# A change to a kernel

A Trainium2 kernel in Tile. Each change is traced through the code before it is run; then its result is given, and at the end why.

## The inputs

From the reference program:

~~~python
kernel_name = 'mk_conv_preact_d2_conv_nhwc192_2ff76a'
~~~

The reference program's inputs, by name, type and shape:

~~~text
x: float32 [4, 64, 64, 192]
L0_conv_in_proj_weight: float32 [768, 192]
L0_conv_out_proj_weight: float32 [192, 384]
L0_conv_x_proj_weight: float32 [4, 44, 384]
L0_conv_dt_projs_weight: float32 [4, 384, 12]
L0_conv_dt_projs_bias: float32 [4, 384]
L0_conv_A_logs: float32 [1536, 16]
L0_conv_Ds: float32 [1536]
L0_conv_out_norm_weight: float32 [384]
L0_conv_out_norm_bias: float32 [384]
L1_conv_W_in: float32 [192, 768]
L1_conv_conv_w: float32 [384, 1, 3, 3]
L1_conv_conv_b: float32 [384]
L1_conv_W_x: float32 [384, 44]
L1_conv_W_dt: float32 [12, 384]
L1_conv_b_dt: float32 [384]
L1_conv_A_log: float32 [384, 16]
L1_conv_D_param: float32 [384]
L1_conv_W_out: float32 [384, 192]
L1_conv_gamma: float32 [384]
L1_conv_beta: float32 [384]
~~~

## The kernel

This version passes the check below. Parts that the changes do not touch are left out, as marked.

~~~python
import math
from contextlib import ExitStack
import numpy as np
import concourse.bass as bass
import concourse.tile as tile
from concourse import mybir
from concourse._compat import with_exitstack
F32 = mybir.dt.float32
AF = mybir.ActivationFunctionType
ALU = mybir.AluOpType
NB, HW, CH = 4, 64, 192
L = HW * HW
DI, NS, DR, KD = 384, 16, 12, 4
ND = DI // 128
# ... lines 15 to 18 left out
NXD = DR + 2 * NS
# ... lines 20 to 22 left out
LN_1E12 = math.log(1e12)
# ... lines 24 to 30 left out
class Layer:
    def __init__(self, tc, ctx, consts, second, w, scratch, alive=None):
# ... lines 33 to 48 left out
        self.A = load("A_log", [128, self.n_xp, ND, NS])
# ... lines 50 to 79 left out
    def project(self, src):
        nc, tc, second = self.tc.nc, self.tc, self.second
        with ExitStack() as ctx:
# ... lines 83 to 88 left out
            xT = px.tile([CB, NC2, L], F32, name="xT")
# ... lines 90 to 113 left out
            nc.scalar.activation(rs, rs, AF.Sqrt, bias=self.gn_eps[:CB])
# ... lines 115 to 130 left out
            if second:
                pd, pc = pool("dg", 2), pool("pad", 2)
                rows = LC // HW
                for e in range(ND):
# ... lines 135 to 144 left out
                    for t in range(NCH):
# ... lines 146 to 155 left out
                        nc.scalar.activation(self.u[:, e, t * LC : (t + 1) * LC], cp, AF.Silu, bias=self.cb[:, e : e + 1])
# ... lines 157 to 165 left out
    def scans(self):
        nc, tc, second = self.tc.nc, self.tc, self.second
        with ExitStack() as ctx:
# ... lines 169 to 191 left out
            def prepare(k, c, first):
# ... lines 193 to 198 left out
                xd = pv.tile([NXD, LC], F32, name="xd")
                nc.scalar.copy(xd, xp)
                rows = self.bc_pool.tile([2 * NS, LC], F32, name="rows")
# ... lines 202 to 205 left out
                for d in range(ND):
                    dp = ps_d.tile([128, LC], F32, name="dp")
                    nc.tensor.matmul(
                        dp, self.w_dt[:, ws, d * 128 : (d + 1) * 128], xd[0:DR, :], start=True, stop=True
                    )
                    bias = self.b_dt[:, ws, d : d + 1]
                    nc.scalar.activation(dt[:, d, :], dp, AF.Relu, bias=bias)
                    nc.scalar.activation(e[:, d, :], dp, AF.Abs, bias=bias)
                nc.scalar.activation(e, e, AF.Exp, scale=-1.0)
                nc.scalar.activation(w, e, AF.Identity, bias=self.one)
# ... lines 216 to 222 left out
                if second:
                    cum = w
                    for d in range(ND):
                        nc.vector.tensor_tensor_scan(
# ... lines 227 to 231 left out
                            ALU.add,
# ... lines 233 to 249 left out
            for at, (k, c, first) in enumerate(items):
# ... lines 251 to 253 left out
                for g in range(NS // NG):
                    bct = pb.tile([128, NG, 2, LC], F32, name="bct")
# ... lines 256 to 266 left out
                    if second:
                        for i in range(NG):
                            n = g * NG + i
                            for d in range(ND):
                                nc.scalar.activation(
# ... lines 272 to 274 left out
                                    bias=self.ln_q,
# ... lines 276 to 282 left out
                    for i in range(NG):
                        for d in range(ND):
                            nc.vector.tensor_tensor_scan(
# ... lines 286 to 290 left out
                                ALU.add,
# ... lines 292 to 295 left out
                    for i in range(NG):
                        for d in range(ND):
                            nc.tensor.matmul(
# ... lines 299 to 302 left out
                                stop=(g == NS // NG - 1 and i == NG - 1),
# ... lines 304 to 306 left out
                for d in range(ND):
                    to = view(self.y[:, d, :], k, c)
                    if k == 0 and not short:
                        nc.vector.scalar_tensor_tensor(
                            to, view(self.u[:, d, :], k, c), self.dsum[:, d : d + 1], fold(yp[d]), ALU.mult, ALU.add
# ... lines 312 to 314 left out
    def finish(self, src, dst):
        nc, tc = self.tc.nc, self.tc
        with ExitStack() as ctx:
# ... lines 318 to 324 left out
            for t in range(NCH):
# ... lines 326 to 342 left out
                nc.scalar.activation(rs, var, AF.Sqrt, bias=self.ln_eps)
                nc.vector.reciprocal(rs, rs)
                nc.vector.tensor_mul(dif, dif, bc(rs, 1, ND))
                for d in range(ND):
                    nc.vector.tensor_scalar(
                        dif[:, d, :], dif[:, d, :], self.gamma[:, d : d + 1], self.beta[:, d : d + 1], ALU.mult, ALU.add
# ... lines 349 to 363 left out
class FirstLayer:
    def __init__(self, tc, ctx, consts, w, gate, dram):
# ... lines 366 to 379 left out
        self.A = load("A_log", [128, KD, ND, NS])
# ... lines 381 to 394 left out
    def run(self, srcs, dsts):
        with self.tc.tile_pool(name="xT", bufs=1) as px:
            self.xT = px.tile([CB, NC2, L], F32, name="xT")
            self.w_in = px.tile([CB, NC2, 2 * DI], F32, name="w_in")
            self.bias = px.tile([128, 2 * ND], F32, name="bias")
# ... lines 400 to 404 left out
    def between(self, done, todo, b):
        tc = self.tc
        with ExitStack() as ctx:
# ... lines 408 to 410 left out
            if done:
                sbuf = pool("fy", 8), pool("fz", 3), pool("fl", 2), pool("fs", 1), pool("fw", 2)
                banks = (2, 2) if todo else (4, 4)
                steps.append(self.finish_steps(done, sbuf, (psum("fm", banks[0]), psum("fo", banks[1])), pool("fc", 1)))
            if todo:
                banks = (2, 2) if done else (3, 4)
                pm, pt = psum("pm", banks[0]), psum("pt", banks[1])
                steps.append(self.project_steps(todo[0], self.ys[b], pool("ld", 2 if done else 3), pool("st", 1), pm, pt))
# ... lines 419 to 422 left out
    def norm(self, src, pl, ps, pt):
        nc, xT, w_in = self.tc.nc, self.xT, self.w_in
# ... lines 425 to 449 left out
        nc.scalar.activation(rs, rs, AF.Sqrt, bias=self.gn_eps[:CB])
# ... lines 451 to 463 left out
        nc.vector.tensor_scalar_mul(self.bias, bp, -1.0)
# ... lines 465 to 474 left out
    def project_steps(self, src, y, pl, ps, pm, pt):
# ... lines 476 to 480 left out
        for t in range(NCH):
            u = pl.tile([128, ND, LC], F32, name="u")
            for e in range(ND):
                pp = self.in_proj(pm.tile([128, LC], F32, name="pp"), e, t)
                nc.scalar.activation(u[:, e, :], pp, AF.Identity, bias=self.bias[:, e : e + 1])
            for j in range(NJ):
                q = pt.tile([128, DI], F32, name="q", tag="tp")
                for e in range(ND):
                    nc.tensor.transpose(q[:, e * 128 : (e + 1) * 128], u[:, e, j * 128 : (j + 1) * 128], self.ident)
                ut = pl.tile([128, DI], F32, name="ut", bufs=3)
                nc.scalar.copy(ut, q)
                du = pl.tile([128, DI], F32, name="du", bufs=3)
                nc.vector.tensor_mul(du, q, self.dsum)
                at = slice(t * LC + j * 128, t * LC + (j + 1) * 128)
                nc.sync.dma_start(self.uT_dram[at, :], ut)
                nc.sync.dma_start(y[at, :], du)
            for by_col in range(2):
                xp = pm.tile([2 * NX, LC], F32, name="xp", tag="pp")
                for d in range(ND):
                    nc.tensor.matmul(
                        xp, self.w_xp[:, d, by_col, :], u[:, d, :], start=(d == 0), stop=(d == ND - 1)
                    )
                if by_col:
                    to = xw.rearrange("p (w h) -> p h w", h=HW)[:, t * rows : (t + 1) * rows, :]
                    of = xp.rearrange("p (h w) -> p h w", w=HW)
                    nc.vector.tensor_scalar(to, of, self.xbias, None, ALU.add)
                else:
                    xh = pl.tile([2 * NX, LC], F32, name="xh")
                    nc.vector.tensor_scalar(xh, xp, self.xbias, None, ALU.add)
                    nc.sync.dma_start(self.xp_dram[0][:, t * LC : (t + 1) * LC], xh)
            yield True
        for c in range(NCH):
            nc.sync.dma_start(self.xp_dram[1][:, c * LC : (c + 1) * LC], xw[:, c * LC : (c + 1) * LC])
    def scans(self):
        nc, tc = self.tc.nc, self.tc
        with ExitStack() as ctx:
            pool = lambda name, bufs, **k: ctx.enter_context(tc.tile_pool(name=name, bufs=bufs, **k))
            p1, p2, p3 = pool("b1", 1), pool("b2", 2), pool("b3", 3)
            pk = pool("ca", 2)
            ps_y = pool("psy", 1, space=bass.MemoryType.PSUM)
            ps_x = pool("psx", 3, space=bass.MemoryType.PSUM)
            ps_m = pool("psm", 2, space=bass.MemoryType.PSUM)
            ident = self.ident
            n8 = LC // HW
            def along(ap, k):
                return ap if k < 2 else ap[:, ::-1]
            def last(ap, k):
                return ap[..., LC - 1 : LC] if k < 2 else ap[..., 0:1]
            def rows(tile_, dram, k, c):
                if k % 2 == 0:
                    return [(tile_, dram[c * LC : (c + 1) * LC, :].rearrange("(j p) e -> p j e", p=128))]
                v = dram.rearrange("(h w) e -> w h e", w=HW)[c * n8 : (c + 1) * n8]
                v = v.rearrange("(j s) h e -> s h j e", s=2)
                return [(tile_[s * HW : (s + 1) * HW], v[s]) for s in range(2)]
            def load(name, dram, k, c):
                t = p1.tile([128, NJ, DI], F32, name=name)
                for to, of in rows(t, dram, k, c):
                    nc.sync.dma_start(to, of)
                return t
            class Item:
                def __init__(self, k, c):
                    self.k, self.c = k, c
                    self.yold = None
                    r0 = k // 2 * NX
                    self.rows = xp_dram[k % 2][r0 : r0 + NX, c * LC : (c + 1) * LC]
                    self.dp = [None] * ND
                    self.first = c == (0 if k < 2 else NCH - 1)
                def load_rows(self):
                    self.xd = p2.tile([NX, LC], F32, name="xd")
                    nc.sync.dma_start(self.xd, self.rows)
                def turn_b(self):
                    self.bp = ps_m.tile([128, NJ, NS], F32, name="bp", tag="m")
                    for j in range(NJ):
                        part = self.xd[32:48, j * 128 : (j + 1) * 128]
                        nc.tensor.transpose(self.bp[:, j, :], part, ident[32:48, 32:48])
                def keep_b(self):
                    self.bT = p3.tile([128, NJ, NS], F32, name="bT")
                    nc.vector.tensor_copy(self.bT, self.bp)
                def dt_rows(self, d):
                    self.dp[d] = ps_m.tile([128, LC], F32, name="dp", tag="m")
                    w = w_dt[:, self.k, d * 128 : (d + 1) * 128]
                    nc.tensor.matmul(self.dp[d], w, self.xd[0 : DR + 1, :], start=True, stop=True)
# ... lines 563 to 569 stand in the diff
                    self.wl = p1.tile([128, ND, LC], F32, name="wl")
                    nc.gpsimd.tensor_scalar(self.wl, self.e, 1.0, 1.0, ALU.add, ALU.mult)
                def minus(self):
                    self.dt = p2.tile([128, ND, LC], F32, name="dt")
                    nc.gpsimd.tensor_scalar(self.dt, self.wl, -1.0, 1.0, ALU.add, ALU.mult)
                def log(self):
                    nc.scalar.activation(self.wl, self.wl, AF.Ln)
                def rest(self):
                    nc.gpsimd.tensor_tensor(self.e, self.e, self.dt, ALU.subtract)
                def total(self):
                    nc.gpsimd.tensor_tensor(self.e, self.e, self.wl, ALU.add)
                def delta(self, d):
                    nc.vector.scalar_tensor_tensor(
                        self.dt[:, d, :], self.dp[d], 0.0, self.e[:, d, :], ALU.max, ALU.add
                    )
                def load_u(self):
                    self.uT = load("uT", uT_dram, self.k, self.c)
                def turn(self, b):
                    if b == 0:
                        self.tp = [None] * ND
                        self.dtuT = p2.tile([128, NJ * DI], F32, name="dtuT")
                    self.tp[b] = ps_m.tile([128, LC], F32, name="tp", tag="m")
                    for i in range(NJ):
                        j, d = divmod(b * NJ + i, ND)
                        nc.tensor.transpose(
                            self.tp[b][:, i * 128 : (i + 1) * 128], self.dt[:, d, j * 128 : (j + 1) * 128], ident
                        )
                def times_u(self, b):
                    part = slice(b * LC, (b + 1) * LC)
                    nc.vector.tensor_mul(
                        self.dtuT[:, part], self.tp[b], self.uT.rearrange("p j e -> p (j e)")[:, part]
                    )
                def steps(self):
# ... lines 603 to 609 stand in the diff
                    for d in range(ND):
                        r += [(1, 5 + d, "pe", s(self.dt_rows, d)), (1, 7 + d, "dve", s(self.delta, d))]
                    for b in range(ND):
                        r += [(1, 10 + b, "pe", s(self.turn, b)), (1, 11 + b, "dve", s(self.times_u, b))]
                    return r
            w_dt, uT_dram, xp_dram = self.w_dt, self.uT_dram, self.xp_dram
            items = []
            for k in (0, 1):
                for i in range(NCH):
                    pair = [Item(k, i), Item(k + 2, NCH - 1 - i)]
                    items += pair if i < NCH // 2 else pair[::-1]
            flat = [(it, n) for it in items for n in range(NS)]
            N = len(flat)
            carry, xTs, xs, as_, hs, cs, both = {}, {}, {}, {}, {}, {}, {}
            def b_product(g):
                it, n = flat[g]
                xTs[g] = p3.tile([128, NJ, DI], F32, name="xT")
                for j in range(NJ):
                    nc.scalar.mul(xTs[g][:, j, :], it.dtuT[:, j * DI : (j + 1) * DI], it.bT[:, j, n : n + 1])
            def c_rows(g):
                it, n = flat[g]
                cs[g] = p3.tile([128, 2, LC], F32, name="bct")
                nc.sync.dma_start(cs[g], it.rows[48 + n : 50 + n, :].partition_broadcast(128))
            def decay(g):
                it, n = flat[g]
                as_[g] = p3.tile([128, ND, LC], F32, name="a")
                for d in range(ND):
                    scale = self.A[:, it.k, d, n : n + 1]
                    nc.scalar.activation(as_[g][:, d, :], it.dt[:, d, :], AF.Exp, scale=scale)
            def turn_x(g, d):
                xs[g, d] = ps_x.tile([128, LC], F32, name="x")
                for j in range(NJ):
                    nc.tensor.transpose(
                        xs[g, d][:, j * 128 : (j + 1) * 128], xTs[g][:, j, d * 128 : (d + 1) * 128], ident
                    )
            def scan(g, d):
                it, n = flat[g]
                if d == 0 and n % 2 == 0:
                    both[g] = p3.tile([128, 2, ND, LC], F32, name="h")
                    hs[g], hs[g + 1] = both[g][:, 0], both[g][:, 1]
                nc.vector.tensor_tensor_scan(
                    along(hs[g][:, d, :], it.k),
                    along(as_[g][:, d, :], it.k),
                    along(xs.pop((g, d)), it.k),
                    0.0 if it.first else carry[it.k, n - n % 2][:, n % 2, d : d + 1],
                    ALU.mult,
                    ALU.add,
                )
                if d == ND - 1 and n % 2:
                    kept = carry[it.k, n - 1] = pk.tile([128, 2, ND], F32, name=f"carry{it.k // 2}_{n}")
                    nc.vector.tensor_reduce(kept, last(both.pop(g - 1), it.k), mybir.AxisListType.X, ALU.max)
            def c_product(g):
                it, n = flat[g]
                nc.gpsimd.tensor_tensor(hs[g], hs[g], bc(cs[g - n % 2][:, n % 2, :], 1, ND), ALU.mult)
            def add_y(g, b):
                it, n = flat[g]
                if n == 0 and b == 0:
                    it.yp = [ps_y.tile([128, LC], F32, name=f"yp{i}") for i in range(ND)]
                for i in range(NJ):
                    j, d = divmod(b * NJ + i, ND)
                    nc.tensor.matmul(
                        it.yp[b][:, i * 128 : (i + 1) * 128],
                        hs[g][:, d, j * 128 : (j + 1) * 128],
                        ident,
                        start=n == 0 and i == 0,
                        stop=n == NS - 1,
                        is_transpose=True,
                        skip_group_check=True,
                    )
            def end_y(it, b):
                if b == 0:
                    it.yt = p1.tile([128, NJ, DI], F32, name="yt")
                part = slice(b * LC, (b + 1) * LC)
                yt, yo = (t.rearrange("p j e -> p (j e)")[:, part] for t in (it.yt, it.yold))
                nc.vector.tensor_add(yt, it.yp[b], yo)
                if b == ND - 1:
                    for of, to in rows(it.yt, self.y_dram, it.k, it.c):
                        nc.sync.dma_start(to, of)
            zs = {}
            def gate_in(t, e):
                zs[t, e] = self.in_proj(ps_m.tile([128, LC], F32, name="zp", tag="m"), ND + e, t)
            def gate_out(t, e):
                if e == 0:
                    zs[t] = p1.tile([128, ND, LC], F32, name="zg")
                nc.scalar.activation(zs[t][:, e, :], zs.pop((t, e)), AF.Identity, bias=self.bias[:, ND + e : ND + e + 1])
                if e == ND - 1:
                    nc.sync.dma_start(self.gate[t], zs.pop(t))
            with tc.manual_schedule(engines={nc.tensor.engine, nc.scalar.engine, nc.vector.engine, nc.gpsimd.engine}):
                tc.keep_in_program_order(nc.scalar.preload_act_table_set("natural_log_exp_and_others"))
                plan = {}
                for i, it in enumerate(items):
                    for ahead, n, engine, f in it.steps():
                        if i < ahead:
                            f()
                        else:
                            plan.setdefault((i - ahead) * NS + n, []).append((engine, f))
                for t in range(NCH):
                    for e in range(ND):
                        plan.setdefault(t * NS + 13 + e, []).append(("pe", lambda t=t, e=e: gate_in(t, e)))
                        plan.setdefault(t * NS + 15 + e, []).append(("act", lambda t=t, e=e: gate_out(t, e)))
                def prepare(g, engine):
                    for e, f in plan.get(g, []):
                        if e == engine:
                            f()
                c_rows(0)
                b_product(0)
                b_product(1)
                decay(0)
                for d in range(ND):
                    turn_x(0, d)
                LAG = 3
                late = []
                for g in range(N + LAG + 1):
                    i, n = divmod(g, NS)
                    it = items[i] if g < N else None
                    before = items[i - 1] if i > 0 else None
                    prepare(g, "act")
                    if g + 2 < N:
                        if g % 2 == 0:
                            c_rows(g + 2)
                        b_product(g + 2)
                    if g + 1 < N:
                        decay(g + 1)
                    adds = [[] for _ in range(ND)]
                    ready = [x for x in late if x <= g - LAG and (n > LAG or x // NS < i)][:2]
                    for j, (x, b) in enumerate((x, b) for x in ready for b in range(ND)):
                        adds[j // len(ready)].append((add_y, x, b))
                    late = [x for x in late if x not in ready]
                    for d in range(ND):
                        if g < N:
                            scan(g, d)
                        if d == 1:
                            prepare(g, "dve")
                        if before is not None and (n, d) in ((LAG - 1, 2), (LAG, 0), (LAG, 1)):
                            end_y(before, {2: 0, 0: 1, 1: 2}[d])
                        if g + 1 < N:
                            turn_x(g + 1, d)
                        for f, *a in adds[d]:
                            f(*a)
                    if g < N:
                        prepare(g, "pe")
                        if n % 2:
                            c_product(g - 1)
                            c_product(g)
                        late.append(g)
                        prepare(g, "pool")
                        if n == 8:
                            it.yold = load("yold", self.y_dram, it.k, it.c)
    def finish(self, batches):
        with ExitStack() as ctx:
            pool = lambda name, bufs, **k: ctx.enter_context(self.tc.tile_pool(name=name, bufs=bufs, **k))
            sbuf = pool("fy", 14), pool("fz", 4), pool("fl", 3), pool("fs", 2), pool("fw", 3)
            banks = [pool(name, 4, space=bass.MemoryType.PSUM) for name in ("fm", "fo")]
            for _ in self.finish_steps(batches, sbuf, banks, pool("fc", 1)):
                pass
    def finish_steps(self, batches, sbuf, banks, pc):
        nc = self.tc.nc
        py, pz, pl, ps, pw = sbuf
        pm, po = banks
        w_out = pc.tile([128, ND, CH], F32, name="w_out")
        nc.sync.dma_start(w_out, self.w["w_out"])
        pos = lambda a, t: a[t * LC : (t + 1) * LC, :].rearrange("(j p) c -> p j c", p=128)
        def start(y):
            r = []
            for t in range(NCH):
                yt = py.tile([128, NJ, DI], F32, name="yt")
                nc.sync.dma_start(yt, pos(y, t))
                r.append([yt])
            for lo, hi in ((0, 2), (2, NCH)):
                n = (hi - lo) * NJ
                mv = ps.tile([128, n, 2], F32, name=f"mv{lo}")
                for t in range(lo, hi):
                    st = pw.tile([128, NJ, nc.vector.BN_STATS_DIM], F32, name="st")
                    for j in range(NJ):
                        nc.vector.bn_stats(st[:, j, :], r[t][0][:, j, :])
                        nc.vector.bn_aggr(mv[:, (t - lo) * NJ + j, :], st[:, j, :])
                rs = ps.tile([128, n], F32, name=f"rs{lo}")
                nc.scalar.activation(rs, mv[:, :, 1], AF.Sqrt, bias=self.ln_eps)
                nc.vector.reciprocal(rs, rs)
                off = ps.tile([128, n], F32, name=f"off{lo}")
                nc.vector.scalar_tensor_tensor(off, mv[:, :, 0], -1.0, rs, ALU.mult, ALU.mult)
                for t in range(lo, hi):
                    part = slice((t - lo) * NJ, (t - lo + 1) * NJ)
# ... lines 793 to 799 left out
        def gated(zg, yt, rs, off):
            for j in range(NJ):
                part = yt[:, j, :]
                nc.scalar.activation(part, part, AF.Identity, scale=rs[:, j : j + 1], bias=off[:, j : j + 1])
            v = pw.tile([128, ND, LC], F32, name="v")
            for d in range(ND):
# ... lines 806 to 810 left out
                nc.scalar.activation(
                    v[:, d, :], vp, AF.Identity, bias=self.beta[:, d : d + 1], scale=self.gamma[:, d : d + 1]
# ... lines 813 to 831 left out
        v = gated(zgs.pop(0), *ready[0][0])
        for i, (b, t) in enumerate(flat):
            if i + 2 < len(flat):
                b2, t2 = flat[i + 2]
                zgs.append(load_gate(batches[b2][3], t2))
# ... lines 837 to 839 left out
            if i + 1 < len(flat):
                b1, t1 = flat[i + 1]
                more = gated(zgs.pop(0), *ready[b1][t1])
# ... lines 843 to 845 left out
class Chunk:
    def __init__(self, name, width, dram=None, whole=None):
        self.name, self.width, self.whole = name, width, whole
        if dram is not None:
            shapes = {"dt": [128, ND, LC], "cum": [128, ND, LC], "dtuT": [128, NJ, DI], "bT": [128, NJ, NS]}
            shapes["rows"] = [NS, LC]
            self.dram = {n: dram.tile(shape, F32, name=f"{n}_{name}") for n, shape in shapes.items()}
    def shapes(self):
        nb = self.width // 128
        return {"dt": [128, ND, self.width], "cum": [128, ND, self.width], "dtuT": [128, nb, DI], "bT": [128, nb, NS]}
    def pieces(self, name, t):
        if self.whole is None:
            return [(t, self.dram[name])]
        of, n, r = self.whole.dram[name], self.width // KD, []
        if name in ("dt", "cum"):
            to = t.rearrange("p d (h k w) -> p d h k w", h=2, w=n)
            of = of.rearrange("p d (h k w) -> p d h k w", h=2, w=SEG)
            for d in range(ND):
                for h in range(2):
                    r.append((to[:, d, h], of[:, d, h, :, h * (SEG - n) : h * (SEG - n) + n]))
            return r
        for k in range(KD):
            block, at = divmod(k * n, 128)
            lo = 0 if k < 2 else SEG - n
            r.append((t[at : at + n, block, :], of[lo : lo + n, k, :]))
# ... lines 871 to 876 left out
        of = self.whole.dram["rows"][lo:hi, :].rearrange("n (h k w) -> h k n w", h=2, w=SEG)
        at = lambda h: slice(h * (SEG - n), h * (SEG - n) + n)
# ... lines 879 to 881 left out
def scan_add(nc, to, a, b, first, backward):
    along = (lambda v: v[:, ::-1]) if backward else (lambda v: v)
    nc.vector.tensor_tensor_scan(along(to), along(a), along(b), first, ALU.mult, ALU.add)
class SecondLayer(FirstLayer):
    CLASSES = ((0, 1, 2 * SEG), (1, 4, SEG), (4, 8, SEG // 2), (8, 16, SEG // 4))
    def __init__(self, tc, ctx, consts, w, dram, alive):
# ... lines 888 to 901 left out
        self.A = load("A_log", [128, 1, ND, NS])
        nc.scalar.activation(self.A, self.A, AF.Exp)
        nc.vector.tensor_scalar_mul(self.A, self.A, -1.0)
        self.A_half = wp.tile([128, 1, ND, NS], F32, name="A_half_s")
# ... lines 906 to 920 left out
        for at in (0, SEG, 3 * SEG - 1, 4 * SEG - 1):
# ... lines 922 to 927 left out
    def run(self, batches):
# ... lines 929 to 931 left out
        for b in range(len(ucs)):
            main, ext = (Chunk(f"{name}{b}", LC, self.dram) for name in "ME")
            chunks.append([main, ext, Chunk(f"S{b}", LC // 2, whole=main), Chunk(f"Q{b}", LC // 4, whole=main)])
# ... lines 935 to 937 left out
    def project(self, batches):
        nc, tc = self.tc.nc, self.tc
        with ExitStack() as ctx:
# ... lines 941 to 948 left out
            def normed(src):
                self.xT = px.tile([CB, NC2, L], F32, name="xT")
                self.w_in = ps.tile([CB, NC2, 2 * DI], F32, name="w_in")
                self.bias = ps.tile([128, 2 * ND], F32, name="bias")
                self.norm(src, pl, ps, pt)
                return self.xT, self.w_in, self.bias
            ready = normed(batches[0][0])
            for b, (_, y, gate, uc_dram) in enumerate(batches):
                xT, w_in, bias = ready
# ... lines 958 to 961 left out
                for e in range(ND):
# ... lines 963 to 967 left out
                    for t in range(NCH):
                        nc.scalar.activation(
                            pad[:, 1 + t * rows : 1 + (t + 1) * rows, 1 : 1 + HW],
                            in_proj(e, t).rearrange("p (h w) -> p h w", w=HW),
                            AF.Identity,
                            bias=bias[:, e : e + 1],
                        )
                    for q in range(2):
# ... lines 976 to 980 left out
                        nc.scalar.activation(acc, part(0), AF.Identity, scale=weight(0))
                        for tap in range(1, 9):
                            nc.vector.scalar_tensor_tensor(acc, part(tap), weight(tap), acc, ALU.mult, ALU.add)
                        nc.scalar.activation(u, acc, AF.Silu, bias=self.cb[:, e : e + 1])
# ... lines 985 to 1009 left out
                for t in range(NCH):
                    for e in range(ND):
                        zg = pl.tile([128, LC], F32, name="zg")
                        nc.scalar.activation(zg, in_proj(ND + e, t), AF.Identity, bias=bias[:, ND + e : ND + e + 1])
                        nc.sync.dma_start(gate[t][:, e, :], zg)
    def prepare(self, ucs, batches):
        nc, tc = self.tc.nc, self.tc
        with ExitStack() as ctx:
# ... lines 1018 to 1026 left out
            def dt_rows(xd, d):
                dp = ps_d.tile([128, LC], F32, name="dp")
                w = self.w_dt[:, 0, d * 128 : (d + 1) * 128]
                nc.tensor.matmul(dp, w, xd[0 : DR + 1, :], start=True, stop=True)
                return dp
            def start(uc_dram, r):
# ... lines 1033 to 1037 left out
                xd = p3.tile([NX, LC], F32, name="xd")
                nc.scalar.activation(xd, xp, AF.Identity, bias=self.xbias)
                e = p3.tile([128, ND, LC], F32, name="e")
                for d in range(ND):
                    nc.scalar.activation(e[:, d, :], dt_rows(xd, d), AF.Abs)
# ... lines 1043 to 1045 left out
                nc.gpsimd.tensor_scalar(wl, e, 1.0, 1.0, ALU.add, ALU.mult)
                nc.gpsimd.tensor_scalar(dt, wl, -1.0, 1.0, ALU.add, ALU.mult)
                nc.gpsimd.tensor_tensor(e, e, dt, ALU.subtract)
                nc.scalar.activation(wl, wl, AF.Ln)
                nc.gpsimd.tensor_tensor(e, e, wl, ALU.add)
# ... lines 1051 to 1075 left out
            def keep(chunk, xd, dt, cum, e):
                nc.sync.dma_start(chunk.dram["rows"], xd[48:64, :])
                bp = ps_x.tile([128, NJ, NS], F32, name="bp", tag="xp")
                for j in range(NJ):
                    nc.tensor.transpose(bp[:, j, :], xd[32:48, j * 128 : (j + 1) * 128], ident[32:48, 32:48])
                bT = p3.tile([128, NJ, NS], F32, name="bT")
# ... lines 1082 to 1094 left out
            for i, (b, r) in enumerate(order):
                if i + 1 < len(order):
                    ready.append(start(ucs[order[i + 1][0]], order[i + 1][1]))
                uc, xd, e, dt = ready.pop(0)
                for d in range(ND):
                    nc.vector.scalar_tensor_tensor(dt[:, d, :], dt_rows(xd, d), 0.0, e[:, d, :], ALU.max, ALU.add)
# ... lines 1101 to 1107 left out
    def scans(self, batches, ys):
        nc, tc = self.tc.nc, self.tc
        with ExitStack() as ctx:
# ... lines 1111 to 1132 left out
            def by_state(g, of, to, func, scale=1.0, bias=0.0):
                it, states, _ = flat[g]
                w = HALF // len(states)
                if len(states) == 4:
# ... lines 1137 to 1144 left out
                    nc.scalar.activation(to, to, func, scale=scale, bias=bias)
                    return
                A = self.A if scale == 1.0 else self.A_half
                for i, n in enumerate(states):
                    for d in range(ND):
                        nc.scalar.activation(
# ... lines 1151 to 1154 left out
                            bias=bias,
# ... lines 1156 to 1171 left out
                xTs[g] = p3.tile([128, NJ, DI], F32, name="xT")
# ... lines 1173 to 1176 left out
                cs[g] = p3.tile([128, LC], F32, name="bct")
# ... lines 1178 to 1183 left out
            def scan(g, d):
# ... lines 1185 to 1187 left out
                x, h, a = xs.pop((g, d)), hs[g], as_[g]
                nc.vector.scalar_tensor_tensor(x, sg[g][:, d, :], 1.0, x, ALU.add, ALU.mult)
# ... lines 1190 to 1244 left out
            def store(y, b, near):
# ... lines 1246 to 1248 left out
                for k, lo in enumerate((near, near, L - far, L - far)):
                    if k % 2 == 0:
                        r.append((ys[b][lo : lo + SEG, :], y[:, k, :]))
# ... lines 1252 to 1254 left out
            def store_next():
                to, of = stores.pop(0)
                nc.gpsimd.dma_start(to, of, accum_op=ALU.add)
# ... lines 1258 to 1323 left out
        uT = dr.tile([L, DI], F32, name="uT")
# ... lines 1325 to 1347 left out
def _arrays(i):
    c = lambda a: np.ascontiguousarray(a)
    a = {name: np.asarray(v) for name, v in i.items()}
    order = list(range(DR)) + [DR + t * NS + n for n in range(NS) for t in range(2)]
    chan = lambda v: c(v.reshape(ND, 128).T)
    def layer(p, w_in, xp, w_dt, b_dt, a_log, d, w_out, gamma, beta):
        k = xp.shape[0]
        return {
# ... lines 1356 to 1359 left out
            f"{p}A_log": c(a_log.reshape(k, ND, 128, NS).transpose(2, 0, 1, 3)),
# ... lines 1361 to 1381 left out
    xp[:, :DR], xp[:, 32:48], xp[:, 48:] = x0[:, :DR], x0[:, DR : DR + NS], x0[:, DR + NS :]
# ... lines 1383 to 1392 left out
    xp[:DR], xp[32:48], xp[48:] = x1[:DR], x1[DR : DR + NS], x1[DR + NS :]
# ... lines 1394 to 1416 left out
~~~

## The check

Each version is built for the chip and then run in the instruction-level simulator with its race detector on. The run must end, and the outputs must be finite and agree with the reference within bounds. A version can fail by a data race, a semaphore race, a deadlock, NaN or inf, wrong values, a read of memory that it has not written, or a refusal by the build. The simulator fills memory that was never written with NaN and refuses most reads of bytes that still belong to an earlier tile. Tile gives a tile its slot at its first write; tiles of one tag take their slots in the order in which the code first writes them, while other ready work may be reordered; a deadlock over slots is found when the kernel is built.

## Change 1, to the kernel above

~~~diff
--- before.py
+++ after.py
@@ -563,7 +563,7 @@
                 def absolute(self, d):
                     if d == 0:
                         self.e = p1.tile([128, ND, LC], F32, name="e")
-                    nc.scalar.activation(self.e[:, d, :], self.dp[d], AF.Abs)
+                    nc.vector.tensor_scalar(self.e[:, d, :], self.dp[d], 0.0, None, ALU.abs_max)
                 def exp(self):
                     nc.scalar.activation(self.e, self.e, AF.Exp, scale=-1.0)
                 def plus(self):
@@ -603,7 +603,7 @@
                     s = lambda f, *a: (lambda: f(*a))
                     r = [(3, 12, "pool", self.load_rows), (2, 0, "pe", self.turn_b), (2, 1, "dve", self.keep_b)]
                     for d in range(ND):
-                        r += [(2, 7 + d, "pe", s(self.dt_rows, d)), (2, 10 + d, "act", s(self.absolute, d))]
+                        r += [(2, 7 + d, "pe", s(self.dt_rows, d)), (2, 8 + d, "dve", s(self.absolute, d))]
                     r += [(2, 13, "act", self.exp), (2, 14, "pool", self.plus), (2, 14, "pool", self.load_u)]
                     r += [(2, 15, "pool", self.minus), (1, 2, "act", self.log)]
                     r += [(1, 1, "pool", self.rest), (1, 4, "pool", self.total)]
~~~

### Trace

1. The diff, hunk by hunk.
   - Hunk 1, `absolute(d)`: the ScalarE `Abs` activation from `self.dp[d]` (PSUM, pool `psm`, tag "m", 2 bufs) into `self.e[:, d, :]` (SBUF, pool `b1`, tag "e", 1 buf) becomes a VectorE `tensor_scalar` with scalar 0.0, second scalar None, op `abs_max`.
   - Hunk 2, `steps()`: `absolute(d)` moves from slot `10 + d` on "act" to slot `8 + d` on "dve"; `dt_rows(d)` stays at `7 + d` on "pe". Lead stays 2.

2. Operand legality. `self.dp[d]` is [128, 512] fp32, 2 KiB, one bank; it is the only tensor input, so the limit of one PSUM tensor input holds. The output is fp32 in SBUF, same shape. The form `tensor_scalar(out, in, scalar, None, op)` already occurs as `nc.vector.tensor_scalar(xh, xp, self.xbias, None, ALU.add)`, there with a pointer scalar; here 0.0 is an immediate, which the Trainium skill's VectorE page allows as an fp32 instruction immediate. Does `ALU.abs_max` exist? No printed line uses it. If it means max(|x|, |0|), the result is |dp|, the same as `Abs`. The remaining risk is the name, which no printed line settles.

3. Order of emission in one trip g. `prepare(g, "act")` comes first; then for d=0..2: `scan`, at d==1 `prepare(g, "dve")`, `turn_x(g+1, d)`, adds; then `prepare(g, "pe")`, c_products, and `prepare(g, "pool")`. So `dt_rows(0)` is emitted at the end of trip 7 and `absolute(0)` in the middle of trip 8. `dt_rows(1)` follows at the end of 8, `absolute(1)` in 9; `dt_rows(2)` at the end of 9, `absolute(2)` in 10. Each read follows its write. `exp` at 13 on act follows all three.

4. Tag "m", two slots: does the earlier read disturb first-write order or create a cycle? The users per 16 trips, with item offsets: pe at 0 `turn_b`; 5,6,7 `dt_rows` lead 1; 7,8,9 `dt_rows` lead 2; 10,11,12 `turn`; 13,14,15 `gate_in`. Readers: 1 `keep_b`; 7,8,9 `delta`; 8,9,10 `absolute`; 11,12,13 `times_u`; 15,16,17 `gate_out` on act.
   Writes by trip end: 5 A0, 6 A1, 7 A2 and B0, 8 B1, 9 B2, 10 T0, 11 T1, 12 T2, 13 G0, 14 G1, 15 G2, 16 turn_b. Releases: A0 at 7 (dve, before pe), A1 at 8, A2 at 9, B0 at 8, B1 at 9, B2 at 10.
   At end of 7: A0 was released, A1 is live, A2 takes the second slot, and B0 then needs A1's slot, whose release `delta(1)` is emitted in trip 8.

5. Is that a cycle? B0's matmul waits on A1's read by VectorE in trip 8. On the PE queue, the trip-8 transposes `turn_x(9, d)` stand behind B0. VectorE in trip 8: `scan(8, 0)`, `scan(8, 1)`, then the dve plan; the scans need `turn_x(8, *)`, emitted in trip 7 before B0. So `delta(1)` can run if it precedes `absolute(0)` in the plan, or if it does not wait on B0.

6. Order inside plan[8]. Plan entries are appended by item i ascending, each at `(i - ahead) * NS + n`. For trip block t, item t+1 supplies the lead-1 entries and item t+2 the lead-2 ones. Item t+1 is appended earlier, so plan[16t+8] on dve holds `delta(1)` of t+1 before `absolute(0)` of t+2. In plan[7] on pe, `dt_rows(2)` precedes B0 likewise. Thus `delta(1)` runs, frees A1, B0 writes, `absolute(0)` reads.
   VectorE then stalls briefly at `absolute(0)`, but B0 needs only `delta(1)` and xd. No cycle.

7. Trip 8 end: B1 needs the slot of A2, released by `delta(2)` in trip 9 before `absolute(1)`. Trip 9 scans need `turn_x(9, d)`, emitted on PE before B1: fine. Trip 9 end: B2 needs B0's slot, released in trip 8. T0 at 10: B1's slot, released in 9. T1 at 11: B2, released in 10. T2: T0, released in trip 11. Formerly `absolute` on act at 10 to 12 held these longer, so pressure falls.

8. The `e` slot, tag "e", one buffer. `absolute(0)` of item t+2 is now the first write of its e, in trip 8. Who still reads item t+1's e? `delta(d)` at trips 7, 8, 9 reads `self.e[:, d, :]`. `delta(2)` of t+1 is emitted in trip 9, after `absolute(0)` in trip 8. The new e needs the old tile's release, which depends on all its accessors, `delta(2)` included. Formerly `absolute(0)` stood at 10, after 9.

9. Does program order bind? VectorE is inside `manual_schedule(engines={... nc.vector.engine ...})`, so `absolute(0)` stands ahead of `delta(2)` on one in-order queue, yet waits for it to free the single `e` slot. Items t+1 and t+2 both exist in block 0: item 1's `delta(2)` is in plan[9], item 2's `absolute(0)` in plan[8]. Item 1's `absolute` ran up front, as i < ahead, so its e is live. The wait cannot be met.

10. Forecast: the slot cycle on `e` at trip 8 is certain on the printed order and is found at build as a deadlock; the `abs_max` name is a lesser risk.

Verdict before the run: it deadlocks (chance of passing: 4 in 100).

### Result

The version deadlocked.

~~~text
DeadlockException: Deadlock detected!
Tile yold_2100 (needed by I-2101, InstDMACopy from kernel.py::538) is waiting for a slot of tag 'yold' (without tag= or offset=, a tile's tag is its name) of pool 'b1' (bufs=1); all of that tag's slots are held by yold_1339.
Tile uT_1631 (needed by I-1632, InstDMACopy from kernel.py::538) is waiting for a slot of tag 'uT' (without tag= or offset=, a tile's tag is its name) of pool 'b1' (bufs=1); all of that tag's slots are held by uT_929.
Tile xd_2295 (needed by I-2296, InstDMACopy from kernel.py::550) is waiting for a slot of tag 'xd' (without tag= or offset=, a tile's tag is its name) of pool 'b2' (bufs=2); all of that tag's slots are held by xd_1534, xd_933.
Tile e_1316 (needed by I-1317, InstTensorScalarPtr from kernel.py::566) is waiting for a slot of tag 'e' (without tag= or offset=, a tile's tag is its name) of pool 'b1' (bufs=1); all of that tag's slots are held by e_918.
Tile bct_1486 (needed by I-1487, InstDMACopy from kernel.py::632) is waiting for a slot of tag 'bct' (without tag= or offset=, a tile's tag is its name) of pool 'b3' (bufs=3); all of that tag's slots are held by bct_1200, bct_1292, bct_1388.
Tile x_1328 (needed by I-1329, InstMatmult from kernel.py::642) is waiting for a slot of tag 'x' (without tag= or offset=, a tile's tag is its name) of pool 'psx' (bufs=3); all of that tag's slots are held by x_1277, x_1305, x_1318.
Tile xT_1390 (needed by I-1391, InstActivation from kernel.py::628) is waiting for a slot of tag 'xT' (without tag= or offset=, a tile's tag is its name) of pool 'b3' (bufs=3); all of that tag's slots are held by xT_1244, xT_1294, xT_1341.
If the tiles on a line above must be live at the same time, raise bufs= for their tag or give some of them another tag.
  line 1413, in kernel: with tile.TileContext(nc) as tc:
~~~

## Trying a fix

Steps 8 and 9 of the trace found this fault: `e_1316`, needed by I-1317 at line 566, waits in pool 'b1' for the slot held by `e_918`. A repair that keeps `absolute` on VectorE and one buffer for `e` must queue `absolute(0)` behind `delta(2)` and, for tag "m", keep `absolute(1)` ahead of `times_u(0)`.

~~~diff
--- before.py
+++ after.py
@@ -604,5 +604,5 @@
                     r = [(3, 12, "pool", self.load_rows), (2, 0, "pe", self.turn_b), (2, 1, "dve", self.keep_b)]
                     for d in range(ND):
-                        r += [(2, 7 + d, "pe", s(self.dt_rows, d)), (2, 8 + d, "dve", s(self.absolute, d))]
+                        r += [(2, 7 + d, "pe", s(self.dt_rows, d)), (2, 9 + d, "dve", s(self.absolute, d))]
                     r += [(2, 13, "act", self.exp), (2, 14, "pool", self.plus), (2, 14, "pool", self.load_u)]
                     r += [(2, 15, "pool", self.minus), (1, 2, "act", self.log)]
~~~

In trip 9 the older item's `delta(2)` is appended first, so it frees `e` before `absolute(0)`. Slots of tag "m" hold too: `absolute(1)` in trip 10 frees the bank that `turn(0)` needs, ahead of `times_u(0)` in trip 11; at `10 + d` those two would form a cycle. `exp` at 13 still follows. The build accepted the name `abs_max`; its value in the simulator is the main remaining risk. Chance of passing: 90 in 100.

The patched version was refused by the build.

~~~text
DOES NOT COMPILE: (TensorScalarPtr: I-862)Source Kernel "kernel:"File "kernel.py",line 566 [INTERNAL_ERROR] [NCC_IXCG864] ISA check failed
 6# 0x0000561B1205959B in bin/walrus_driver
[cut]
~~~

### A second try, on top of the first

The first fault is gone: no deadlock is reported, and the refusal it hid now shows. The message, cut at its end, names TensorScalarPtr I-862 at line 566 and NCC_IXCG864, a failed ISA check in code generation. Line 566 is the change's `abs_max` instruction in `absolute`. Step 2 asked only whether the name exists; it does, but the instruction is refused. The printed `tensor_scalar` with `None` and `ALU.add` also reads PSUM, so the likely culprit is the operation `abs_max`, though the message names no field. A repair that keeps `absolute` on VectorE must form |x| there from other operations and read `self.dp[d]` once per instruction, since a second PSUM input reads as zeros. First e = max(-x, 0), then e = max(x, 0) + e, the latter in the form that `delta` uses.

~~~diff
--- before.py
+++ after.py
@@ -564,5 +564,8 @@
                     if d == 0:
                         self.e = p1.tile([128, ND, LC], F32, name="e")
-                    nc.vector.tensor_scalar(self.e[:, d, :], self.dp[d], 0.0, None, ALU.abs_max)
+                    nc.vector.tensor_scalar(self.e[:, d, :], self.dp[d], -1.0, 0.0, ALU.mult, ALU.max)
+                    nc.vector.scalar_tensor_tensor(
+                        self.e[:, d, :], self.dp[d], 0.0, self.e[:, d, :], ALU.max, ALU.add
+                    )
                 def exp(self):
                     nc.scalar.activation(self.e, self.e, AF.Exp, scale=-1.0)
~~~

One of the two terms is always zero, so the sum is exactly |x|. The second instruction has the operations and operand spaces of `delta`, and its in-place output matches the printed `acc` update. Both stand in one step on VectorE, so slots of `e` and tag "m" are freed in the order that the first try built. The open risk is the pair `mult`, `max` with immediates on a PSUM input, or another refusal behind the cut. Chance of passing: 92 in 100.

The patched version passed the check.

The run confirms both edits together; the patched version was not run on a chip. It cures the fault and keeps `absolute` on VectorE, but gives up the slot `8 + d` and the single instruction. "The build accepted the name `abs_max`" is false: only Tile did, and the build refused the instruction. Whether operation or operand form was at fault stays untested; so does the cycle foretold at `10 + d`.

## Why change 1 failed

Rule, from the code and the deadlock message: under a tag with one buffer, a new tile waits for every access to the old one, and an engine in `manual_schedule` keeps program order, so no access to the old tile may stand behind the new tile's first write on one such engine, or wait for something that does. Before the change, `10 + d` put `absolute(0)` a trip after `delta(2)`.

Second rule, from the refusal: an instruction that Tile accepts must still pass the ISA check. The ScalarE `Abs` had passed it; the `abs_max` form did not.

On a chip. The build stops while the instructions are being ordered, so no program exists and nothing reaches a chip.

The trace in hindsight. Right outcome, right cause. Steps 8 and 9 decided it.

Step 6 is false in "VectorE then stalls briefly at `absolute(0)`" and "`absolute(0)` reads": the instruction waits for ever on `e`. Its "No cycle" holds only for the tag "m" slots. Step 7's "B1 needs the slot of A2" does not follow: with `absolute(0)` at 8, B0's slot is released in trip 8, before A2's, and Tile takes slots from a free pool. B1 then takes B0's slot, so "B2 needs B0's slot, released in trip 8" does not follow either. The verdict does not rest on it.

Step 2's "The remaining risk is the name" is too narrow. The name exists, since the instruction was created, but the build refused that instruction once the deadlock was gone. The change thus held a second fault, which the trace did not find. The values of `abs_max` were never run; the patched version passes with |x| formed from `mult`, `max` and `add`.

To carry over. When a step that first writes a tile of a one-buffer tag moves to another engine or an earlier trip, list the previous tile's accesses and check that none is queued later on the same in-order engine or waits, through another engine, for work queued there. Treat an operation that no printed line uses as open until the build has accepted the whole instruction.
